# Attention phase: splitting of the transposed softmax shifts moved from GpSimd to VectorE, with new slots for the shift transposes and the sigmoid

A Trainium2 kernel in raw Bass, reviewed for correctness before it was run.

## The reference

~~~python
import numpy as np
import jax
import jax.numpy as jnp
def _softmax(x, axis=-1):
    return jax.nn.softmax(x, axis=axis)
def _gelu(x):
    return jax.nn.gelu(x, approximate=True)
def _silu(x):
    return jax.nn.silu(x)
def _sigmoid(x):
    return jax.nn.sigmoid(x)
def _layernorm(x, axis=-1, eps=1e-05):
    m = jnp.mean(x, axis=axis, keepdims=True)
    v = jnp.var(x, axis=axis, keepdims=True)
    return (x - m) / jnp.sqrt(v + eps)
def _scatter_add(tgt, idx, src, axis=0):
    return tgt.at[idx].add(src)
def _segment_sum(src, seg, n):
    return jax.ops.segment_sum(src, seg, n)
kernel_name = 'mk_recurrent_d2_jaxref_r8_ad037d'
def setup_inputs(seed: int=0):
    np.random.seed(seed)
    _w = jnp.asarray
    def _L0_attn_setup():
        import jax, jax.numpy as jnp
        import numpy as np
        import math
        N_EMBD = 128
        N_HEAD = 16
        HEAD = N_EMBD // N_HEAD
        LAMBDA_INIT = 0.8 - 0.6 * math.exp(-0.3 * (4 - 1))
        EPS = 1e-05
        key = jax.random.key(seed)
        ks = jax.random.split(key, 12)
        s = 1.0 / math.sqrt(N_EMBD)
        inp = {'x': jax.random.normal(ks[0], (2, 256, N_EMBD), dtype=jnp.float32), 'q1_w': jax.random.normal(ks[1], (N_EMBD, N_EMBD), dtype=jnp.float32) * s, 'q2_w': jax.random.normal(ks[2], (N_EMBD, N_EMBD), dtype=jnp.float32) * s, 'k1_w': jax.random.normal(ks[3], (N_EMBD, N_EMBD), dtype=jnp.float32) * s, 'k2_w': jax.random.normal(ks[4], (N_EMBD, N_EMBD), dtype=jnp.float32) * s, 'v_w': jax.random.normal(ks[5], (N_EMBD, 2 * N_EMBD), dtype=jnp.float32) * s, 'c_w': jax.random.normal(ks[6], (2 * N_EMBD, N_EMBD), dtype=jnp.float32) * (1.0 / math.sqrt(2 * N_EMBD)), 'lambda_q1': jax.random.normal(ks[7], (N_HEAD, HEAD), dtype=jnp.float32) * 0.1, 'lambda_k1': jax.random.normal(ks[8], (N_HEAD, HEAD), dtype=jnp.float32) * 0.1, 'lambda_q2': jax.random.normal(ks[9], (N_HEAD, HEAD), dtype=jnp.float32) * 0.1, 'lambda_k2': jax.random.normal(ks[10], (N_HEAD, HEAD), dtype=jnp.float32) * 0.1}
        return inp
    _L0_attn_in = _L0_attn_setup()
    def _L0_ffn_setup():
        import math
        import jax, jax.numpy as jnp
        import numpy as np
        B, S, D, H, E, K = (4, 256, 128, 512, 8, 2)
        CAPACITY_RATIO = 1.05
        key = jax.random.key(seed)
        k0, k1, k2, k3 = jax.random.split(key, 4)
        x = jax.random.normal(k0, (B, S, D), jnp.float32)
        Wg = jax.random.normal(k1, (D, E), jnp.float32) * 0.02
        W1 = jax.random.normal(k2, (E, D, H), jnp.float32) * 0.02
        b1 = jnp.zeros((E, H), jnp.float32)
        W2 = jax.random.normal(k3, (E, H, D), jnp.float32) * 0.02
        b2 = jnp.zeros((E, D), jnp.float32)
        return {'x': x, 'Wg': Wg, 'W1': W1, 'b1': b1, 'W2': W2, 'b2': b2}
    _L0_ffn_in = _L0_ffn_setup()
    def _L1_attn_setup():
        import jax, jax.numpy as jnp
        import numpy as np
        EMBED_DIM = 128
        NUM_HEADS = 16
        HEAD_DIM = EMBED_DIM // NUM_HEADS
        WINDOW = 128
        key = jax.random.key(seed)
        ks = jax.random.split(key, 9)
        B, T, C = (1, 256, EMBED_DIM)
        s = 1.0 / np.sqrt(C)
        inp = {'x': jax.random.normal(ks[0], (B, T, C), dtype=jnp.float32), 'wq': jax.random.normal(ks[1], (C, C), dtype=jnp.float32) * s, 'bq': jnp.zeros((C,), dtype=jnp.float32), 'wk': jax.random.normal(ks[2], (C, C), dtype=jnp.float32) * s, 'bk': jnp.zeros((C,), dtype=jnp.float32), 'wv': jax.random.normal(ks[3], (C, C), dtype=jnp.float32) * s, 'bv': jnp.zeros((C,), dtype=jnp.float32), 'wo': jax.random.normal(ks[4], (C, C), dtype=jnp.float32) * s, 'bo': jnp.zeros((C,), dtype=jnp.float32)}
        return inp
    _L1_attn_in = _L1_attn_setup()
    def _L1_ffn_setup():
        import jax, jax.numpy as jnp
        import numpy as np
        B, S, H = (4, 256, 128)
        D_FF = 4 * H
        NUM_EXPERTS = 8
        TOP_K = 2
        key = jax.random.key(seed)
        ks = jax.random.split(key, 6)
        scale = 0.02
        return {'hidden_states': jax.random.normal(ks[0], (B, S, H), dtype=jnp.float32), 'w_router': jax.random.normal(ks[1], (NUM_EXPERTS, H), dtype=jnp.float32) * scale, 'w1': jax.random.normal(ks[2], (NUM_EXPERTS, D_FF, H), dtype=jnp.float32) * scale, 'b1': jnp.zeros((NUM_EXPERTS, D_FF), dtype=jnp.float32), 'w2': jax.random.normal(ks[3], (NUM_EXPERTS, H, D_FF), dtype=jnp.float32) * scale, 'b2': jnp.zeros((NUM_EXPERTS, H), dtype=jnp.float32)}
    _L1_ffn_in = _L1_ffn_setup()
    _d = {'L0_attn_x': _L0_attn_in['x'], 'L0_attn_q1_w': _L0_attn_in['q1_w'], 'L0_attn_q2_w': _L0_attn_in['q2_w'], 'L0_attn_k1_w': _L0_attn_in['k1_w'], 'L0_attn_k2_w': _L0_attn_in['k2_w'], 'L0_attn_v_w': _L0_attn_in['v_w'], 'L0_attn_c_w': _L0_attn_in['c_w'], 'L0_attn_lambda_q1': _L0_attn_in['lambda_q1'], 'L0_attn_lambda_k1': _L0_attn_in['lambda_k1'], 'L0_attn_lambda_q2': _L0_attn_in['lambda_q2'], 'L0_attn_lambda_k2': _L0_attn_in['lambda_k2'], 'L0_ffn_Wg': _L0_ffn_in['Wg'], 'L0_ffn_W1': _L0_ffn_in['W1'], 'L0_ffn_b1': _L0_ffn_in['b1'], 'L0_ffn_W2': _L0_ffn_in['W2'], 'L0_ffn_b2': _L0_ffn_in['b2'], 'L1_attn_wq': _L1_attn_in['wq'], 'L1_attn_bq': _L1_attn_in['bq'], 'L1_attn_wk': _L1_attn_in['wk'], 'L1_attn_bk': _L1_attn_in['bk'], 'L1_attn_wv': _L1_attn_in['wv'], 'L1_attn_bv': _L1_attn_in['bv'], 'L1_attn_wo': _L1_attn_in['wo'], 'L1_attn_bo': _L1_attn_in['bo'], 'L1_ffn_w_router': _L1_ffn_in['w_router'], 'L1_ffn_w1': _L1_ffn_in['w1'], 'L1_ffn_b1': _L1_ffn_in['b1'], 'L1_ffn_w2': _L1_ffn_in['w2'], 'L1_ffn_b2': _L1_ffn_in['b2']}
    _x0 = _d['L0_attn_x']
    _d['L0_attn_x'] = jax.random.normal(jax.random.fold_in(jax.random.key(seed), 1), (16, 256, 128), dtype=_x0.dtype)
    del _x0
    return _d
def reference(L0_attn_x, L0_attn_q1_w, L0_attn_q2_w, L0_attn_k1_w, L0_attn_k2_w, L0_attn_v_w, L0_attn_c_w, L0_attn_lambda_q1, L0_attn_lambda_k1, L0_attn_lambda_q2, L0_attn_lambda_k2, L0_ffn_Wg, L0_ffn_W1, L0_ffn_b1, L0_ffn_W2, L0_ffn_b2, L1_attn_wq, L1_attn_bq, L1_attn_wk, L1_attn_bk, L1_attn_wv, L1_attn_bv, L1_attn_wo, L1_attn_bo, L1_ffn_w_router, L1_ffn_w1, L1_ffn_b1, L1_ffn_w2, L1_ffn_b2):
    def _L0_attn_ref(x, q1_w, q2_w, k1_w, k2_w, v_w, c_w, lambda_q1, lambda_k1, lambda_q2, lambda_k2):
        import jax, jax.numpy as jnp
        import numpy as np
        import math
        N_EMBD = 128
        N_HEAD = 16
        HEAD = N_EMBD // N_HEAD
        LAMBDA_INIT = 0.8 - 0.6 * math.exp(-0.3 * (4 - 1))
        EPS = 1e-05
        B, T, C = x.shape
        H, hs = (N_HEAD, HEAD)
        def heads(w, d):
            return (x @ w).reshape(B, T, H, d).transpose(0, 2, 1, 3)
        q1 = heads(q1_w, hs)
        q2 = heads(q2_w, hs)
        k1 = heads(k1_w, hs)
        k2 = heads(k2_w, hs)
        v = heads(v_w, 2 * hs)
        scale = 1.0 / math.sqrt(hs)
        causal = jnp.tril(jnp.ones((T, T), dtype=bool))
        neg = jnp.float32(-jnp.inf)
        att1 = jnp.einsum('bhqd,bhkd->bhqk', q1, k1) * scale
        att2 = jnp.einsum('bhqd,bhkd->bhqk', q2, k2) * scale
        att1 = jax.nn.softmax(jnp.where(causal, att1, neg), axis=-1)
        att2 = jax.nn.softmax(jnp.where(causal, att2, neg), axis=-1)
        lam1 = jnp.exp(jnp.sum(lambda_q1 * lambda_k1, axis=-1))
        lam2 = jnp.exp(jnp.sum(lambda_q2 * lambda_k2, axis=-1))
        lam = (lam1 - lam2 + LAMBDA_INIT)[None, :, None, None]
        att = att1 - lam * att2
        y = jnp.einsum('bhqk,bhkd->bhqd', att, v)
        mu = jnp.mean(y, axis=-1, keepdims=True)
        var = jnp.mean(jnp.square(y - mu), axis=-1, keepdims=True)
        y = (y - mu) / jnp.sqrt(var + EPS)
        y = y * (1.0 - LAMBDA_INIT)
        y = y.transpose(0, 2, 1, 3).reshape(B, T, 2 * C)
        return y @ c_w
    def _L0_ffn_ref(x, Wg, W1, b1, W2, b2):
        import math
        import jax, jax.numpy as jnp
        import numpy as np
        B, S, D, H, E, K = (4, 256, 128, 512, 8, 2)
        CAPACITY_RATIO = 1.05
        b, s, d = x.shape
        e = Wg.shape[1]
        n = b * s
        cap = int(math.ceil(n * K / e * CAPACITY_RATIO))
        xf = x.reshape(n, d)
        probs = jax.nn.softmax(xf @ Wg, axis=-1)
        topv, topi = jax.lax.top_k(probs, K)
        gates = topv / jnp.sum(topv, axis=-1, keepdims=True)
        eidx = topi.reshape(-1)
        oh = jax.nn.one_hot(eidx, e, dtype=jnp.int32)
        pos = jnp.sum(jnp.cumsum(oh, axis=0) * oh, axis=-1) - 1
        keep = pos < cap
        dest = jnp.where(keep, eidx * cap + pos, e * cap)
        xr = jnp.repeat(xf, K, axis=0)
        buf = jnp.zeros((e * cap + 1, d), x.dtype).at[dest].set(xr)
        expert_in = buf[:e * cap].reshape(e, cap, d)
        h = jax.nn.gelu(jnp.einsum('ecd,edh->ech', expert_in, W1) + b1[:, None, :])
        y = jnp.einsum('ech,ehd->ecd', h, W2) + b2[:, None, :]
        yf = jnp.concatenate([y.reshape(e * cap, d), jnp.zeros((1, d), y.dtype)], axis=0)
        gathered = yf[dest]
        w = (gates.reshape(-1) * keep.astype(gates.dtype))[:, None]
        out = (gathered * w).reshape(n, K, d).sum(axis=1).reshape(b, s, d)
        return out
    def _L1_attn_ref(x, wq, bq, wk, bk, wv, bv, wo, bo):
        import jax, jax.numpy as jnp
        import numpy as np
        EMBED_DIM = 128
        NUM_HEADS = 16
        HEAD_DIM = EMBED_DIM // NUM_HEADS
        WINDOW = 128
        B, T, C = x.shape
        H, D, W = (NUM_HEADS, HEAD_DIM, WINDOW)
        def proj(w, b):
            return (x @ w.T + b).reshape(B, T, H, D).transpose(0, 2, 1, 3)
        q = proj(wq, bq)
        k = proj(wk, bk)
        v = proj(wv, bv)
        idx = jnp.arange(T)[:, None] + jnp.arange(W)[None, :] - (W - 1)
        valid = idx >= 0
        idxc = jnp.clip(idx, 0, T - 1)
        kw = k[:, :, idxc]
        vw = v[:, :, idxc] * valid[None, None, :, :, None]
        scores = jnp.einsum('bhtd,bhtwd->bhtw', q, kw)
        scores = jnp.where(valid[None, None], scores, 0.0) / np.sqrt(D)
        attn = jax.nn.softmax(scores, axis=-1)
        ctx = jnp.einsum('bhtw,bhtwd->bhtd', attn, vw)
        out = ctx.transpose(0, 2, 1, 3).reshape(B, T, C)
        return out @ wo.T + bo
    def _L1_ffn_ref(hidden_states, w_router, w1, b1, w2, b2):
        import jax, jax.numpy as jnp
        import numpy as np
        B, S, H = (4, 256, 128)
        D_FF = 4 * H
        NUM_EXPERTS = 8
        TOP_K = 2
        Bc, Sc, Hc = hidden_states.shape
        E = w_router.shape[0]
        dtype = hidden_states.dtype
        router_logits = jnp.einsum('bsh,eh->bse', hidden_states, w_router)
        topk_values, topk_indices = jax.lax.top_k(router_logits, TOP_K)
        topk_weights = jax.nn.softmax(topk_values.astype(jnp.float32), axis=-1).astype(dtype)
        combine = jnp.sum(jax.nn.one_hot(topk_indices, E, dtype=dtype) * topk_weights[..., None], axis=-2)
        flat = hidden_states.reshape(-1, Hc)
        cw = combine.reshape(-1, E)
        mixed = jnp.zeros_like(flat)
        for e in range(E):
            h1 = jax.nn.gelu(flat @ w1[e].T + b1[e], approximate=False)
            mixed = mixed + cw[:, e:e + 1] * (h1 @ w2[e].T + b2[e])
        return mixed.reshape(Bc, Sc, Hc)
    x = L0_attn_x
    xn = _layernorm(x, axis=-1)
    s = _L0_attn_ref(xn, L0_attn_q1_w, L0_attn_q2_w, L0_attn_k1_w, L0_attn_k2_w, L0_attn_v_w, L0_attn_c_w, L0_attn_lambda_q1, L0_attn_lambda_k1, L0_attn_lambda_q2, L0_attn_lambda_k2)
    g = _silu(_L0_ffn_ref(xn, L0_ffn_Wg, L0_ffn_W1, L0_ffn_b1, L0_ffn_W2, L0_ffn_b2))
    x = x + s * g
    xn = _layernorm(x, axis=-1)
    s = _L1_attn_ref(xn, L1_attn_wq, L1_attn_bq, L1_attn_wk, L1_attn_bk, L1_attn_wv, L1_attn_bv, L1_attn_wo, L1_attn_bo)
    g = _silu(_L1_ffn_ref(xn, L1_ffn_w_router, L1_ffn_w1, L1_ffn_b1, L1_ffn_w2, L1_ffn_b2))
    x = x + s * g
    return x
_drawn_inputs = setup_inputs
def setup_inputs(seed=0):
    import zlib
    import numpy as np
    out = dict(_drawn_inputs(seed))
    spreads = {'L0_ffn_b1': (0.0, 0.8),
     'L0_ffn_b2': (0.0, 0.518),
     'L1_attn_bq': (0.0, 0.8),
     'L1_attn_bk': (0.0, 2.0),
     'L1_attn_bv': (0.0, 0.8),
     'L1_attn_bo': (0.0, 2.0),
     'L1_ffn_b1': (0.0, 0.8),
     'L1_ffn_b2': (0.0, 0.8)}
    factors = {'L0_attn_q1_w': 3.797,
     'L0_attn_q2_w': 6.199,
     'L0_attn_k1_w': 3.77,
     'L0_attn_k2_w': 6.173,
     'L0_attn_v_w': 3.144,
     'L0_attn_c_w': 3.125,
     'L0_attn_lambda_q1': 8.0,
     'L0_attn_lambda_k1': 8.0,
     'L0_attn_lambda_q2': 8.0,
     'L0_attn_lambda_k2': 8.0,
     'L0_ffn_Wg': 3.59,
     'L0_ffn_W1': 6.743,
     'L0_ffn_W2': 6.125,
     'L1_attn_wq': 8.0,
     'L1_attn_wk': 8.0,
     'L1_attn_wv': 8.0,
     'L1_attn_wo': 7.347,
     'L1_ffn_w_router': 7.532,
     'L1_ffn_w1': 8.0,
     'L1_ffn_w2': 8.0}
    for name, (base, spread) in spreads.items():
        noise = np.random.default_rng([zlib.crc32(name.encode()), seed]).standard_normal(out[name].shape)
        drawn = base * np.exp(spread * noise) if base else spread * noise
        out[name] = jnp.asarray(drawn.astype(out[name].dtype))
    for name, factor in factors.items():
        out[name] = (out[name] * factor).astype(out[name].dtype)
    return out
~~~

## The kernel before

This version passed the check below.

Parts that the change does not touch are left out, as marked.

~~~python
from contextlib import ExitStack
import math
import concourse.bass as bass
from concourse import mybir
ALU = mybir.AluOpType
ACT = mybir.ActivationFunctionType
AX = mybir.AxisListType
F32 = mybir.dt.float32
BF16 = mybir.dt.bfloat16
I32 = mybir.dt.int32
U32 = mybir.dt.uint32
P = 128
BATCH, SEQ, C = 16, 256, 128
NTOK = BATCH * SEQ
NT = NTOK // P
QB = SEQ // P
HEADS = 16
HD = C // HEADS
EXPERTS, HIDDEN, TOPK = 8, 512, 2
HB = HIDDEN // P
CAP = int(math.ceil(NTOK * TOPK / EXPERTS * 1.05))
LAMBDA_INIT = 0.8 - 0.6 * math.exp(-0.3 * (4 - 1))
EPS = 1e-5
SCALE = 1.0 / math.sqrt(HD)
MASKED = -1.0e30
BELOW = -3.0e38
TILES = NTOK * TOPK // P + EXPERTS
Q_PIECE = (0, 0, 0, 1, 1, 2)
K_PIECE = (0, 1, 2, 0, 1, 0)
RUNS = ((0, 3), (3, 2), (5, 1))
SHIFT_ROW = len(Q_PIECE) * HD
NPIECE = 3
class Resident:
    pass
def build_constants(nc, R, D):
    with ExitStack() as ctx:
        sb = lambda name, shape, dt=F32: ctx.enter_context(nc.sbuf_tensor(f"const_{name}", shape, dt))
# ... lines 38 to 40 left out
        loads = ctx.enter_context(nc.semaphore("const_loads"))
        lam_loads = ctx.enter_context(nc.semaphore("lam_loads"))
        filled = ctx.enter_context(nc.semaphore("const_filled"))
        cut = ctx.enter_context(nc.semaphore("const_cut"))
        lam_chain = ctx.enter_context(nc.semaphore("lam_chain"))
        lam_exp = ctx.enter_context(nc.semaphore("lam_exp"))
        lam_row = ctx.enter_context(nc.semaphore("lam_row"))
        lam_spread = ctx.enter_context(nc.semaphore("lam_spread"))
        ones_rows = ctx.enter_context(nc.semaphore("ones_rows"))
        zero_tile_ready = ctx.enter_context(nc.semaphore("zero_tile_ready"))
# ... lines 51 to 83 left out
        @block.gpsimd
        def _(pool):
            nc.gpsimd.memset(R.xn[:, 0, :], 0.0).then_inc(zero_tile_ready, 1)
            nc.gpsimd.memset(R.ident[:], 0.0).then_inc(filled, 1)
            nc.gpsimd.memset(R.ones[:], 1.0).then_inc(filled, 1)
            nc.gpsimd.memset(R.before[:], 1.0).then_inc(filled, 1)
            nc.gpsimd.memset(m32[:], 0.0).then_inc(filled, 1)
            pool.wait_ge(filled, 4)
            nc.gpsimd.affine_select(out=R.ident[:], in_=R.ident[:], compare_op=ALU.not_equal, fill=1.0, base=0,
                                    pattern=[[-1, P]], channel_multiplier=1).then_inc(cut, 1)
# ... lines 94 to 101 left out
            nc.gpsimd.affine_select(out=m32[:, 3, :], in_=m32[:, 3, :], compare_op=ALU.is_gt, fill=MASKED, base=0,
                                    pattern=[[-1, P]], channel_multiplier=1).then_inc(cut, 1)
            pool.wait_ge(cut, 6)
            nc.gpsimd.tensor_copy(R.ident_bf[:], R.ident[:])
            D0q, D0k, Wq, Wk = (m32[:, i, :] for i in range(4))
# ... lines 107 to 117 left out
            nc.gpsimd.iota(R.outside[:], [[0, 1]], base=P - 1, channel_multiplier=-1, allow_small_or_imprecise_dtypes=True).then_inc(cut, 1)
            pool.wait_ge(cut, 7)
            nc.gpsimd.tensor_scalar(R.no_outside[:], R.outside[:], 0.5, BELOW, ALU.is_lt, ALU.mult)
        @block.vector
        def _(dve):
# ... lines 123 to 135 left out
            dve.wait_ge(lam_exp, 1)
            nc.vector.tensor_tensor(lam_row_t[0:1, :], lam_sum[0:1, 0, :], lam_sum[0:1, 1, :], ALU.subtract).then_inc(lam_chain, 1)
            dve.wait_ge(lam_chain, 5)
            nc.vector.tensor_scalar(lam_row_t[0:1, :], lam_row_t[0:1, :], LAMBDA_INIT, None, ALU.add).then_inc(lam_row, 1)
# ... lines 140 to 150 left out
def build_layernorm(nc, R, layer):
    CH = 4
    TC = NT // CH
    with ExitStack() as ctx:
        sem = lambda name: ctx.enter_context(nc.semaphore(f"ln{layer}_{name}"))
        sb = lambda name, shape: ctx.enter_context(nc.sbuf_tensor(f"ln{layer}_{name}", shape, F32))
# ... lines 157 to 169 left out
        def _(dve):
# ... lines 171 to 175 left out
            def mean_of(c):
                link(nc.vector.tensor_reduce(total[:, cs[c]], R.x[:, cs[c], :], AX.X, ALU.add))
                link(nc.vector.tensor_scalar(mean[:, cs[c]], total[:, cs[c]], 1.0 / C, None, ALU.mult))
                nc.vector.tensor_tensor(xn[:, cs[c], :], R.x[:, cs[c], :], wide(mean[:, cs[c]]), ALU.subtract).then_inc(centred, 1)
            def variance(c):
                dve.wait_ge(squared, c + 1)
# ... lines 182 to 202 left out
        @block.gpsimd
        def _(pool):
            nc.gpsimd.memset(half[:], -0.5).then_inc(half_ready, 1)
            pool.wait_ge(half_ready, 1)
            for c in range(CH):
                pool.wait_ge(var_ready, c + 1)
                nc.gpsimd.tensor_tensor(rstd[:, cs[c]], var[:, cs[c]], half[:], ALU.pow).then_inc(rstd_ready, 1)
        @block.tensor
# ... lines 211 to 218 left out
def build_router(nc, R, layer):
    E = EXPERTS
    with ExitStack() as ctx:
        sem = lambda name: ctx.enter_context(nc.semaphore(f"rt{layer}_{name}"))
        sb = lambda name, shape: ctx.enter_context(nc.sbuf_tensor(f"rt{layer}_{name}", shape, F32))
# ... lines 224 to 263 left out
        def _(dve):
# ... lines 265 to 280 left out
            nc.vector.tensor_tensor(chosen[:], onehot[0][:], onehot[1][:], ALU.add).then_inc(chosen_ready, 1)
            nc.vector.tensor_tensor(gap[:], best[:, 1, :], best[:, 0, :], ALU.subtract).then_inc(gap_ready, 1)
            link(nc.vector.memset(ones[:], 1.0))
            dve.wait_ge(counted, 1)
# ... lines 285 to 320 left out
def build_experts(nc, R, D, layer):
    gelu = ACT.Gelu if layer else ACT.Gelu_apprx_tanh
    W1, W2, B1, B2 = 0, HIDDEN, HIDDEN + HB * C, HIDDEN + HB * C + HB
    WIDTH = B2 + C
    DEPTH = 4
    with ExitStack() as ctx:
        sem = lambda name: ctx.enter_context(nc.semaphore(f"ex{layer}_{name}"))
        sb = lambda name, shape, dt=F32: ctx.enter_context(nc.sbuf_tensor(f"ex{layer}_{name}", shape, dt))
# ... lines 329 to 367 left out
        def at(j, r, ahead):
            turn, q = j + (r + ahead) // DEPTH, (r + ahead) % DEPTH
            if isinstance(turn, int) and not 0 <= turn < TILES // DEPTH:
                return None
            return turn, q, turn * DEPTH + q
        @block.gpsimd
        def _(pool):
            def body(j):
                for q in range(DEPTH):
                    lone_wait(pool, staged, j * DEPTH + (q + 1))
                    for k in range(TOPK):
                        nc.gpsimd.indirect_dma_start(D["list_in"], bass.IndirectOffsetOnAxis(slots[q][k][:], 0),
                                                     rows[q][:], None).then_inc(scattered[q], 16)
            dispatch(pool, body)
        @block.sync
        def _(sp):
# ... lines 384 to 394 left out
            for t in range(2):
                sp.dma_start(rows[t][:], D["list_in"][t * P:(t + 1) * P, :]).then_inc(loaded[t], 16)
            def body(j, r):
                tile = at(j, r, 5)
                if tile:
                    turn, q, t = tile
                    lone_wait(sp, turned, t - (DEPTH - 1))
                    sp.dma_start(rows[q][:], D["list_in"][bass.ds(t * P, P), :]).then_inc(loaded[q], 16)
                tile = at(j, r, -1)
                if tile:
# ... lines 405 to 411 left out
        def _(pe):
            def body(j, r):
                tile = at(j, r, 2)
                if tile:
                    turn, q, t = tile
                    lone_wait(pe, loaded[q], turn * 16 + 16)
                    wait(pe, turned_out, t - 1)
                    nc.tensor.transpose(turn_ps[q % 2][:, 0:P], rows[q][:], R.ident[:]).then_inc(turned, 1)
                tile = at(j, r, 1)
                if tile:
# ... lines 422 to 452 left out
        def _(dve):
            def stage(j):
                for q in range(DEPTH):
                    lone_wait(dve, scattered[q], j * (16 * TOPK))
                    nc.vector.tensor_copy(rows[q][:], R.xn[:, bass.ds(j * DEPTH + q, 1), :].rearrange("p o c -> p (o c)"))
                    for k in range(TOPK):
                        last = nc.vector.tensor_copy(slots[q][k][:], R.slot[:, bass.ds(j * DEPTH + q, 1), k])
# ... lines 460 to 468 left out
                    nc.vector.tensor_copy(w[q][:], weights[:, bass.ds(e, 1), :].rearrange("p o w -> p (o w)"))
                    dve.wait_ge(turned, t + 1)
                    nc.vector.tensor_copy(rowsT[q % 2][:], turn_ps[q % 2][:, 0:P]).then_inc(turned_out, 1)
                tile = at(j, r, 0)
                if tile:
                    turn, q, t = tile
                    lone_wait(dve, stored[q], turn * 16)
                    dve.wait_ge(down, t + 1)
                    nc.vector.tensor_tensor(result[q][:], out_ps[q % 2][:, 0:C], w[q][:, B2:WIDTH], ALU.add).then_inc(result_ready, 1)
            schedule(dve, body)
def build_attention(nc, R, D, layer):
    A = 2 if layer == 0 else 1
    T = 2 * A
    VD = HD * (2 if layer == 0 else 1)
    VW = 32
    STRIPS = P // VW
    DV = HEADS * VD
    DB = DV // P
    UNITS = 6 * A
    BANKS = 2 * UNITS
    GROUPS = 2 * A
    LOADS = (len(RUNS) * 2 + 1) * 16
    LAST = BATCH - 1
    if layer == 0:
        ORDER = (("turn10", 2), ("turn11", 2), ("qk0", 3), ("qk1", 4), ("v", 5), ("turn00", 8), ("turn01", 8),
                 ("shift", 9), ("rows", 10), ("out", 11))
        DIVIDE = {3: 1, 9: 0}
        SIGMOID = 8
    else:
        ORDER = (("qk0", 0), ("qk1", 1), ("turn00", 2), ("turn01", 2), ("v", 3), ("shift", 4), ("rows", 4), ("out", 5))
        DIVIDE = {3: 0}
        SIGMOID = 4
    SLOT = dict(ORDER)
    NAMES = [n for n, _ in ORDER]
    USES = len(NAMES)
    LEAD = {n: (3 * n // 2, 3 * n // 2 + 1) if n % 2 == 0 else (3 * n // 2 + 1,) for n in range(UNITS * 2 // 3)}
    LAST_LEAD = max(LEAD)
    def has(step, name):
        if not isinstance(step, int):
            return True
        if name.startswith("qk"):
            return step + 2 <= LAST
        if name in ("v", "shift", "maxima"):
            return 0 <= step + 1 <= LAST
        if name in ("rows", "out", "last", f"turn{A - 1}0", f"turn{A - 1}1"):
            return 0 <= step - 1 <= LAST
        return 0 <= step <= LAST
    FIRST_FULL = 2
    def use(step, name):
        if isinstance(step, int):
            before = sum(has(t, n) for t in range(-2, step) for n in NAMES)
            return before + sum(has(step, n) for n in NAMES[:NAMES.index(name)])
        return step * USES + (use(FIRST_FULL, NAMES[0]) - FIRST_FULL * USES + NAMES.index(name))
    with ExitStack() as ctx:
        sem = lambda name: ctx.enter_context(nc.semaphore(f"at{layer}_{name}"))
        def sb(name, shape, dt=F32):
            return ctx.enter_context(nc.sbuf_tensor(f"at{layer}_{name}", shape, dt))
# ... lines 526 to 529 left out
        maxima = sb("maxima", [P, QB, A * HEADS])
        shift = [sb(f"shift{p}", [P, QB, A * HEADS]) for p in range(2)]
        shift_t = sb("shift_t", [A * HEADS, SEQ])
        shift_r = sb("shift_r", [A * HEADS, SEQ])
        shift_p = sb("shift_p", [A * HEADS, NPIECE, SEQ], BF16)
        probs = sb("probs", [P, 2, 3, 1024])
        weighed_t = sb("weighed_t", [P, A, GROUPS // A, 2, SEQ])
# ... lines 537 to 555 left out
        xb_ready = sem("xb_ready")
        g_full, g_free = sem("g_full"), sem("g_free")
        split_chain = sem("split_chain")
        pieces_ready = sem("pieces_ready")
# ... lines 560 to 562 left out
        shift_ready = sem("shift_ready")
        shift_chain = sem("shift_chain")
        shift_p_ready = sem("shift_p_ready")
        shift_out, shift_in = sem("shift_out"), sem("shift_in")
        t_full, t_free = sem("t_full"), sem("t_free")
# ... lines 568 to 587 left out
        G = [R.ps[:, i, :] for i in range(2)]
        s_bank, t_bank = ([R.ps[:, 2 * u + i, :] for i in range(2)] for u in (1, 2))
        Y = [R.ps[:, 6 + i, :].rearrange("p (f s) -> p f s", f=2) for i in range(2)]
        scr, mscr = D["scratch_pieces"], D["scratch_shift"]
        def bank_of(step, name):
            return G[use(step if isinstance(step, int) else FIRST_FULL, name) % 2]
        def wait(eng, s, value):
            if not (isinstance(value, int) and value <= 0):
                eng.wait_ge(s, value)
        def lone_wait(eng, s, value):
            if not (isinstance(value, int) and value <= 0):
                eng.wait_ge(s, value)
                eng.sem_inc(passed, 1)
        def schedule(eng, body):
            for step in (-2, -1, 0, 1):
                body(step, step % 4)
            with eng.Fori(0, (LAST - 3) // 4) as j:
                for r in range(4):
                    body(j * 4 + (FIRST_FULL + r), (FIRST_FULL + r) % 4)
            for step in range(LAST - 1, LAST + 2):
                body(step, step % 4)
        def stack_of(r, a, tensor):
            return stack[r % 2][:, 2 * (r // 2 % 2 if layer else a) + tensor]
        @block.gpsimd
        def _(pool):
            def copy_tokens(b, p):
                nc.gpsimd.tensor_copy(xb[p][:], R.xnT[:, bass.ds(b * SEQ, SEQ)]).then_inc(xb_ready, 1)
            def split_shift(step, b):
                pool.wait_ge(g_free, use(step, "shift") + 1)
                nc.gpsimd.tensor_tensor(shift_r[:], shift_t[:], shift_p[:, 0, :], ALU.subtract).then_inc(shift_chain, 1)
                lone_wait(pool, shift_chain, b * 2 + 1)
                nc.gpsimd.tensor_copy(shift_p[:, 1, :], shift_r[:]).then_inc(shift_chain, 1)
                pool.wait_ge(shift_chain, b * 2 + 2)
                nc.gpsimd.tensor_tensor(shift_p[:, 2, :], shift_r[:], shift_p[:, 1, :], ALU.subtract).then_inc(shift_p_ready, 1)
            def head_norm(b):
                LINKS = 5 + 2 * 4
                n = [0]
                def link(ins):
                    n[0] += 1
                    ins.then_inc(norm_chain, 1)
                    lone_wait(pool, norm_chain, b * LINKS + n[0])
                y0, y1, sqv = (t[:].rearrange("p q h d -> p (q h) d") for t in (*y, sq))
                wide = lambda a: a.unsqueeze(2).broadcast_to([P, QB * HEADS, VD])
                def add_up(values):
                    w = VD // 2
                    while w:
                        dst = sqv[:, :, 0:w] if w > 1 else stat[:].unsqueeze(2)
                        link(nc.gpsimd.tensor_tensor(dst, values[:, :, 0:w], values[:, :, w:2 * w], ALU.add))
                        values, w = sqv, w // 2
                lone_wait(pool, divided, b * A + A)
                link(nc.gpsimd.tensor_tensor(y0, y0, y1, ALU.subtract))
                add_up(y0)
                link(nc.gpsimd.tensor_scalar(stat[:], stat[:], 1.0 / VD, None, ALU.mult))
                link(nc.gpsimd.tensor_tensor(y0, y0, wide(stat[:]), ALU.subtract))
                link(nc.gpsimd.tensor_tensor(sqv, y0, y0, ALU.mult))
                add_up(sqv)
                k2 = (1.0 - LAMBDA_INIT) ** -2
                link(nc.gpsimd.tensor_scalar(stat[:], stat[:], k2 / VD, k2 * EPS, ALU.mult, ALU.add))
                assert n[0] == LINKS
                nc.gpsimd.tensor_tensor(rstd[:], stat[:], half[:], ALU.pow).then_inc(rstd_ready, 1)
                lone_wait(pool, rstd_ready, b + 1)
                nc.gpsimd.tensor_tensor(out_rows[:].rearrange("p q (h d) -> p (q h) d", d=VD), y0, wide(rstd[:]), ALU.mult).then_inc(rows_ready, 1)
            def fetch_ffn(b):
                nc.gpsimd.tensor_copy(slot[:].rearrange("p (t k) -> p t k", k=TOPK), R.slot[:, bass.ds(b * QB, QB), :]).then_inc(slot_ready, 1)
                lone_wait(pool, slot_ready, b + 1)
                for t in range(QB):
                    for k in range(TOPK):
# ... lines 655 to 657 left out
            def mix_ffn(b):
                lone_wait(pool, gathered, (b + 1) * (16 * QB * TOPK))
                for t in range(QB):
                    for k in range(TOPK):
                        coef = R.gate[:, bass.ds(b * QB + t, 1), k].broadcast_to([P, C])
                        nc.gpsimd.tensor_tensor(chosen_y[t][k][:], chosen_y[t][k][:], coef, ALU.mult).then_inc(mix_chain, 1)
                lone_wait(pool, mix_chain, b * 6 + 4)
                for t in range(QB):
                    nc.gpsimd.tensor_tensor(ffn[:, t, :], chosen_y[t][0][:], chosen_y[t][1][:], ALU.add).then_inc(mix_chain, 1)
                lone_wait(pool, mix_chain, b * 6 + 6)
                pool.sem_inc(ffn_ready, 1)
            def gate(step, b):
                tiles = bass.ds(b * QB, QB)
                lone_wait(pool, g_free, use(step, "out") + 1)
                nc.gpsimd.tensor_tensor(s_rows[:], s_rows[:], ffn[:], ALU.mult).then_inc(times_g, 1)
                lone_wait(pool, silu_ready, b + 1)
                lone_wait(pool, times_g, b * 2 + 1)
                nc.gpsimd.tensor_tensor(s_rows[:], s_rows[:], silu[:], ALU.mult).then_inc(times_g, 1)
                lone_wait(pool, times_g, b * 2 + 2)
                nc.gpsimd.tensor_tensor(R.x[:, tiles, :], R.x[:, tiles, :], s_rows[:], ALU.add).then_inc(gated, 1)
            if layer == 0:
                nc.gpsimd.memset(half[:], -0.5).then_inc(half_ready, 1)
                pool.wait_ge(half_ready, 1)
            for vt in v:
                nc.gpsimd.memset(vt[:], 0.0).then_inc(v_clear, 1)
            pool.wait_ge(v_clear, 2)
            for vt in v:
                nc.gpsimd.memset(vt[:, :, :, VD:VD + 1], 1.0).then_inc(v_ones, 1)
            def body(step, r):
                if has(step, "qk0"):
                    copy_tokens(step + 2, r % 2)
                if has(step, "out"):
                    mix_ffn(step - 1)
                if has(step, "now"):
                    fetch_ffn(step)
                if has(step, "rows") and layer == 0:
                    head_norm(step - 1)
                if has(step, "shift"):
                    split_shift(step, step + 1)
                if has(step, "out"):
                    gate(step, step - 1)
            schedule(pool, body)
        @block.sync
        def _(sp):
            def store_pieces(b):
                for a in range(A):
                    lone_wait(sp, stacked[a], b * LOADS)
                lone_wait(sp, pieces_ready, b + 1)
                sp.dma_start(scr.rearrange("t c p s -> p t c s")[:, 0:T], pieces[:]).then_inc(pieces_out, 16)
            def fill_stack(step, b, r, a):
                lone_wait(sp, pieces_out, b * 16 + 16)
                lone_wait(sp, t_full, step * BANKS if layer else step * BANKS + 12 * (a + 1))
                for tensor, which in enumerate((Q_PIECE, K_PIECE)):
                    for first, n in RUNS:
                        piece = scr[2 * a + tensor, which[first]]
                        src = bass.AP(piece.tensor, piece.offset, [[C * SEQ if tensor else 0, n], [HEADS * SEQ, HD], [1, HEADS * SEQ]])
                        sp.dma_start(stack_of(r, a, tensor)[first * HD:(first + n) * HD].rearrange("r h s -> r (h s)"), src).then_inc(stacked[a], 16)
                sp.dma_start(stack_of(r, a, 0)[SHIFT_ROW:SHIFT_ROW + NPIECE],
                             D["zeros"].rearrange("p (h t) -> p h t", h=HEADS)).then_inc(stacked[a], 16)
            def fill_shift(b, r):
                lone_wait(sp, shift_in, b * (16 * A))
                lone_wait(sp, shift_p_ready, b + 1)
                sp.dma_start(mscr[0:A * HEADS], shift_p[:]).then_inc(shift_out, 16)
                lone_wait(sp, shift_out, b * 16 + 16)
                for a in range(A):
# ... lines 723 to 727 left out
            def body(step, r):
                if has(step, "qk0"):
                    store_pieces(step + 2)
                    fill_stack(step, step + 2, r + 2, 0)
                if has(step, "shift"):
                    fill_shift(step + 1, r + 1)
                if has(step, "qk0") and layer == 0:
                    fill_stack(step, step + 2, r + 2, 1)
                if has(step, "out") and layer == 1:
                    store(step - 1)
            schedule(sp, body)
# ... lines 739 to 742 left out
        def _(pe):
            def general(step, name):
                lone_wait(pe, g_free, use(step, name) - 1)
                return bank_of(step, name)
            def project_qk(step, b, p, i):
# ... lines 748 to 783 left out
            def scores(b, batch_r, n, i):
                g, part = divmod(n, 3)
                a, group = divmod(g, 2)
                q, k = (stack_of(batch_r, a, tensor) for tensor in range(2))
                if n == 0 and i == 0:
                    pe.wait_ge(shift_in, b * (16 * A) + 16 * A)
                lone_wait(pe, t_free, b * BANKS + (2 * n + i - 1))
# ... lines 791 to 837 left out
            def project_out(step):
                bank = general(step, "out")
                lone_wait(pe, g_free, use(step, "rows") + 1)
                for qb in range(QB):
                    for db in range(DB):
# ... lines 843 to 848 left out
            def general_use(step, r, name):
# ... lines 850 to 853 left out
                elif name.startswith("turn"):
                    a = int(name[4])
                    turn_weighed(step, step - 1 if a == A - 1 else step, a, int(name[5]))
                elif name == "shift":
                    turn_shift(step, step + 1, 1 - r % 2)
                elif name == "rows":
                    turn_rows(step, step - 1)
                else:
                    project_out(step)
            def body(step, r):
                par = r % 2
                for n in range(UNITS):
                    lead = [(m, i) for m in LEAD.get(n, ()) for i in range(2)] if has(step, "maxima") else []
                    for i in range(2):
                        before = len(lead) // 2 if len(lead) == 2 else 1 if i == 0 else 2
                        for m, bank in lead[0:before] if i == 0 else lead[1:1 + before]:
                            scores_for_max(step + 1, r + 1, m, bank)
                        if has(step, "now"):
                            scores(step, r, n, i)
                    for m, bank in lead[3:4]:
                        scores_for_max(step + 1, r + 1, m, bank)
                    if n < 2 and has(step, "last"):
                        weigh(step - 1, 1 - par, GROUPS - 1, n)
                    if has(step, "now") and n >= 3 and n % 3 < 2:
                        weigh(step, par, n // 3 - 1, n % 3)
                    for name in NAMES:
                        if has(step, name) and n == SLOT[name]:
                            general_use(step, r, name)
            schedule(pe, body)
        @block.scalar
        def _(act):
            act.wait_ge(v_ones, 2)
            def copy_qk(step, b, i):
                if i == 0:
                    lone_wait(act, pieces_out, b * 16)
                bank = bank_of(step, f"qk{i}")
                act.wait_ge(g_full, use(step, f"qk{i}") + 1)
                if layer:
                    nc.scalar.activation(whole[:, i, :], bank[:, 0:SEQ], ACT.Identity, bias=R.bqk[:, i:i + 1])
                    nc.scalar.activation(pieces[:, i, 0, :], bank[:, 0:SEQ], ACT.Identity, bias=R.bqk[:, i:i + 1]).then_inc(g_free, 1)
                else:
                    src = bank.rearrange("p (t s) -> p t s", t=A)
                    nc.scalar.copy(whole[:, A * i:A * i + A, :], src)
                    nc.scalar.copy(pieces[:, A * i:A * i + A, 0, :], src).then_inc(g_free, 1)
            def copy_v(step, p):
                lone_wait(act, weighed, step * (2 * GROUPS))
                act.wait_ge(g_full, use(step, "v") + 1)
                nc.scalar.copy(v[p][:, :, :, 0:VD], bank_of(step, "v")[:, 0:QB * DV].rearrange("p (k h d) -> p k h d", k=QB, d=VD)).then_inc(g_free, 1)
            def exp(b, n):
                if n % 3 == 0:
# ... lines 904 to 910 left out
            def copy_rows(step):
                act.wait_ge(g_full, use(step, "rows") + 1)
                nc.scalar.copy(yT[:].rearrange("p b s -> p (b s)"), bank_of(step, "rows")[:, 0:DB * SEQ]).then_inc(g_free, 1)
            def copy_turned(step, b, a, qb):
                if qb == 0:
                    lone_wait(act, divided, (b - 1) * A + a + 1)
                act.wait_ge(g_full, use(step, f"turn{a}{qb}") + 1)
                nc.scalar.copy(weighed_q[:, a, qb, :, :], bank_of(step, f"turn{a}{qb}").rearrange("p (h d) -> p h d", d=VW)[:, :, 0:VD + 1]).then_inc(g_free, 1)
            def copy_shift(step, b, p):
                lone_wait(act, shift_out, b * 16)
                act.wait_ge(g_full, use(step, "shift") + 1)
                src = bank_of(step, "shift")[0:A * HEADS, 0:SEQ]
                nc.scalar.copy(shift_t[:], src)
                nc.scalar.copy(shift_p[:, 0, :], src).then_inc(g_free, 1)
                if layer:
                    lone_wait(act, divided, b - 1)
                    nc.scalar.activation(zero_exp[p][:], shift[p][:, 0, :], ACT.Exp, scale=SCALE).then_inc(zero_ready, 1)
            def copy_out(step, b):
                act.wait_ge(g_full, use(step, "out") + 1)
                nc.scalar.copy(s_rows[:], bank_of(step, "out")[:, 0:QB * C].rearrange("p (t c) -> p t c", t=QB)).then_inc(g_free, 1)
            def general_use(step, r, name):
                if name.startswith("qk"):
# ... lines 933 to 935 left out
                elif name.startswith("turn"):
                    a = int(name[4])
                    copy_turned(step, step - 1 if a == A - 1 else step, a, int(name[5]))
                elif name == "shift":
                    copy_shift(step, step + 1, 1 - r % 2)
                elif name == "rows":
                    copy_rows(step)
                else:
                    copy_out(step, step - 1)
            def body(step, r):
                for n in range(UNITS):
                    if has(step, "now"):
                        exp(step, n)
                    if has(step, "out") and n == SIGMOID - 1:
                        exp_ffn(step - 1)
                    for name in NAMES:
                        if has(step, name) and n == SLOT[name]:
                            general_use(step, r, name)
            schedule(act, body)
        @block.vector
        def _(dve):
            def split(step, b):
                dve.wait_ge(g_free, use(step, "qk1") + 1)
                nc.vector.tensor_tensor(whole[:], whole[:], pieces[:, :, 0, :], ALU.subtract).then_inc(split_chain, 1)
                dve.wait_ge(split_chain, b * 2 + 1)
                nc.vector.tensor_copy(pieces[:, :, 1, :], whole[:]).then_inc(split_chain, 1)
                dve.wait_ge(split_chain, b * 2 + 2)
                nc.vector.tensor_tensor(pieces[:, :, 2, :], whole[:], pieces[:, :, 1, :], ALU.subtract).then_inc(pieces_ready, 1)
            def search(b, n):
                a, r = divmod(n, 6)
                late = int(r >= 2)
                heads = 4 // (late + 1)
                for i in range(2):
                    h0 = a * HEADS + (2 * (r - 2 * late) + i) * heads
                    dve.wait_ge(s_full, b * BANKS + (2 * n + i + 1))
                    nc.vector.tensor_reduce(maxima[:, late, h0:h0 + heads], s_bank[i].rearrange("p (m k) -> p m k", k=P * (late + 1)),
                                            AX.X, ALU.max).then_inc(s_free, 1)
            def negate(b, p):
                dve.wait_ge(s_free, b * BANKS + BANKS)
                if layer:
                    nc.vector.tensor_scalar(maxima[:, 0, :], maxima[:, 0, :], R.no_outside[:, 0:1], None, ALU.max).then_inc(max_ready, 1)
                    dve.wait_ge(max_ready, b + 1)
                nc.vector.tensor_scalar(shift[p][:], maxima[:], -1.0, None, ALU.mult).then_inc(shift_ready, 1)
            def copy_weighed(b, g):
                dve.wait_ge(weighed, b * (2 * GROUPS) + 2 * (g + 1))
                nc.vector.tensor_copy(weighed_t[:, g // 2, g % 2, :, :], Y[g % 2]).then_inc(y_free, 1)
            def sigmoid(b):
                dve.wait_ge(silu_exp, b + 1)
                nc.vector.tensor_scalar(silu[:], silu[:], 1.0, None, ALU.add).then_inc(silu_chain, 1)
                dve.wait_ge(silu_chain, b + 1)
                nc.vector.reciprocal(silu[:], silu[:]).then_inc(silu_ready, 1)
            def divide(step, b, p, a):
                LINKS = 3
                n = [1 if layer == 0 and a else 0]
                def link(ins):
                    n[0] += 1
                    ins.then_inc(div_chain, 1)
                    dve.wait_ge(div_chain, b * LINKS + n[0])
                wide = lambda a: a.unsqueeze(3).broadcast_to([P, QB, HEADS, VD])
                w, rsum = weighed_q[:, a], rsum_all[:, a]
                dve.wait_ge(g_free, use(step, f"turn{a}1") + 1)
                if layer == 0:
                    link(nc.vector.reciprocal(rsum, w[:, :, :, VD]))
                    if a == 0:
                        wait(dve, rows_ready, b)
                    else:
                        link(nc.vector.tensor_tensor(rsum, rsum, R.lam[:].unsqueeze(1).broadcast_to([P, QB, HEADS]), ALU.mult))
                    nc.vector.tensor_tensor(y[a][:], w[:, :, :, 0:VD], wide(rsum), ALU.mult).then_inc(divided, 1)
                else:
                    dve.wait_ge(zero_ready, b + 1)
                    nc.vector.scalar_tensor_tensor(out=rsum[:, 0, :], in0=zero_exp[p][:], scalar=R.outside[:, 0:1], in1=w[:, 0, :, VD],
                                                   op0=ALU.mult, op1=ALU.add).then_inc(div_chain, 1)
                    n[0] += 1
                    link(nc.vector.tensor_copy(rsum[:, 1, :], w[:, 1, :, VD]))
                    link(nc.vector.reciprocal(rsum, rsum))
                    nc.vector.tensor_tensor(out_rows[:].rearrange("p q (h d) -> p q h d", d=VD), w[:, :, :, 0:VD], wide(rsum), ALU.mult).then_inc(divided, 1)
                assert n[0] == (LINKS if a == A - 1 else 1)
            def body(step, r):
                par = r % 2
                for n in range(UNITS):
                    if has(step, "maxima"):
                        for m in LEAD.get(n, ()):
                            search(step + 1, m)
                        if n == LAST_LEAD:
                            negate(step + 1, 1 - par)
                    if n == 1 and has(step, "last"):
                        copy_weighed(step - 1, GROUPS - 1)
                    if has(step, "now") and n >= 3 and n % 3 == 1:
                        copy_weighed(step, n // 3 - 1)
                    if n in DIVIDE:
                        a = DIVIDE[n]
                        if has(step, f"turn{a}1"):
                            late = a == A - 1
                            divide(step, step - 1 if late else step, 1 - par if late else par, a)
                    if has(step, "qk1") and n == SLOT["qk1"] + 1:
                        split(step, step + 2)
                    if has(step, "out") and n == SIGMOID:
                        sigmoid(step - 1)
            schedule(dve, body)
def build(nc, D):
    D["list_in"] = nc.dram_tensor("list_in", (TILES * P, C), F32).ap()
    D["list_out"] = nc.dram_tensor("list_out", (TILES * P, C), F32).ap()
    D["scratch_pieces"] = nc.dram_tensor("scratch_pieces", (4, NPIECE, C, SEQ), BF16).ap()
    D["scratch_shift"] = nc.dram_tensor("scratch_shift", (2 * HEADS, NPIECE, SEQ), BF16).ap()
    D["zeros"] = nc.dram_tensor("zeros", (NPIECE, HEADS * SEQ), BF16).ap()
    with ExitStack() as ctx:
        def sb(name, shape, dt=F32):
            return ctx.enter_context(nc.sbuf_tensor(name, shape, dt))
        R = Resident()
        R.ps = ctx.enter_context(nc.psum_tensor("ps", [P, 8, 512], F32))
        R.passed = ctx.enter_context(nc.semaphore("passed"))
# ... lines 1047 to 1079 left out
def kernel(**inputs):
# ... lines 1081 to 1101 left out
    for name, a in laid.items():
        a = _np.ascontiguousarray(a)
        arrays[f"in_{name}"] = a
        D[name] = nc.dram_tensor(f"in_{name}", a.shape, _mybir.dt.from_np(a.dtype), kind="ExternalInput").ap()
    out = nc.dram_tensor("out_dram", (BATCH, SEQ, C), F32, kind="ExternalOutput").ap()
# ... lines 1107 to 1111 left out
~~~

## The change

The split of the transposed softmax shift into three bf16 pieces leaves GpSimd, where it queued behind the head norm, and becomes three VectorE instructions. In layer 0 the shift's transpose moves ahead of the `turn00`/`turn01` transposes to slot 8, right after `negate` has run, so the pieces reach the scratch DMA earlier. The sigmoid step moves later in both layers to make room on VectorE. GpSimd keeps the token copies, the FFN fetch and mix, the head norm and the gate.

~~~diff
--- before.py
+++ after.py
@@ -489,16 +489,16 @@
     GROUPS = 2 * A
     LOADS = (len(RUNS) * 2 + 1) * 16
     LAST = BATCH - 1
     if layer == 0:
-        ORDER = (("turn10", 2), ("turn11", 2), ("qk0", 3), ("qk1", 4), ("v", 5), ("turn00", 8), ("turn01", 8),
-                 ("shift", 9), ("rows", 10), ("out", 11))
+        ORDER = (("turn10", 2), ("turn11", 2), ("qk0", 3), ("qk1", 4), ("v", 5), ("shift", 8),
+                 ("turn00", 8), ("turn01", 8), ("rows", 10), ("out", 11))
         DIVIDE = {3: 1, 9: 0}
-        SIGMOID = 8
+        SIGMOID = 10
     else:
         ORDER = (("qk0", 0), ("qk1", 1), ("turn00", 2), ("turn01", 2), ("v", 3), ("shift", 4), ("rows", 4), ("out", 5))
         DIVIDE = {3: 0}
-        SIGMOID = 4
+        SIGMOID = 5
     SLOT = dict(ORDER)
     NAMES = [n for n, _ in ORDER]
     USES = len(NAMES)
     LEAD = {n: (3 * n // 2, 3 * n // 2 + 1) if n % 2 == 0 else (3 * n // 2 + 1,) for n in range(UNITS * 2 // 3)}
@@ -611,15 +611,8 @@
         @block.gpsimd
         def _(pool):
             def copy_tokens(b, p):
                 nc.gpsimd.tensor_copy(xb[p][:], R.xnT[:, bass.ds(b * SEQ, SEQ)]).then_inc(xb_ready, 1)
-            def split_shift(step, b):
-                pool.wait_ge(g_free, use(step, "shift") + 1)
-                nc.gpsimd.tensor_tensor(shift_r[:], shift_t[:], shift_p[:, 0, :], ALU.subtract).then_inc(shift_chain, 1)
-                lone_wait(pool, shift_chain, b * 2 + 1)
-                nc.gpsimd.tensor_copy(shift_p[:, 1, :], shift_r[:]).then_inc(shift_chain, 1)
-                pool.wait_ge(shift_chain, b * 2 + 2)
-                nc.gpsimd.tensor_tensor(shift_p[:, 2, :], shift_r[:], shift_p[:, 1, :], ALU.subtract).then_inc(shift_p_ready, 1)
             def head_norm(b):
                 LINKS = 5 + 2 * 4
                 n = [0]
                 def link(ins):
@@ -691,10 +684,8 @@
                 if has(step, "now"):
                     fetch_ffn(step)
                 if has(step, "rows") and layer == 0:
                     head_norm(step - 1)
-                if has(step, "shift"):
-                    split_shift(step, step + 1)
                 if has(step, "out"):
                     gate(step, step - 1)
             schedule(pool, body)
         @block.sync
@@ -975,8 +966,15 @@
                 if layer:
                     nc.vector.tensor_scalar(maxima[:, 0, :], maxima[:, 0, :], R.no_outside[:, 0:1], None, ALU.max).then_inc(max_ready, 1)
                     dve.wait_ge(max_ready, b + 1)
                 nc.vector.tensor_scalar(shift[p][:], maxima[:], -1.0, None, ALU.mult).then_inc(shift_ready, 1)
+            def split_shift(step, b):
+                dve.wait_ge(g_free, use(step, "shift") + 1)
+                nc.vector.tensor_tensor(shift_r[:], shift_t[:], shift_p[:, 0, :], ALU.subtract).then_inc(shift_chain, 1)
+                dve.wait_ge(shift_chain, b * 2 + 1)
+                nc.vector.tensor_copy(shift_p[:, 1, :], shift_r[:]).then_inc(shift_chain, 1)
+                dve.wait_ge(shift_chain, b * 2 + 2)
+                nc.vector.tensor_tensor(shift_p[:, 2, :], shift_r[:], shift_p[:, 1, :], ALU.subtract).then_inc(shift_p_ready, 1)
             def copy_weighed(b, g):
                 dve.wait_ge(weighed, b * (2 * GROUPS) + 2 * (g + 1))
                 nc.vector.tensor_copy(weighed_t[:, g // 2, g % 2, :, :], Y[g % 2]).then_inc(y_free, 1)
             def sigmoid(b):
@@ -1017,8 +1015,10 @@
                         for m in LEAD.get(n, ()):
                             search(step + 1, m)
                         if n == LAST_LEAD:
                             negate(step + 1, 1 - par)
+                    if has(step, "shift") and n == SLOT["shift"]:
+                        split_shift(step, step + 1)
                     if n == 1 and has(step, "last"):
                         copy_weighed(step - 1, GROUPS - 1)
                     if has(step, "now") and n >= 3 and n % 3 == 1:
                         copy_weighed(step, n // 3 - 1)
~~~

## The check

The check is the build for the chip, then a run in the instruction-level simulator with its race detector on. The run must end, and the outputs must be finite and agree with the reference within bounds. The ways it can end:

A. it passes
B. a data race: two accesses to the same memory (SBUF, PSUM or DRAM) that nothing orders, a PSUM bank conflict among them
C. a semaphore race: a wait that different increments can meet, or an increment or clear that is not ordered with a wait and can change what the wait sees
D. deadlock or hang: instructions wait on each other for ever, whether the build finds the cycle, the simulator stops, or the run times out
E. NaN or inf turns up in an output or on the way
F. wrong values: finite, but they differ from the reference by more than the check allows
G. a read of memory that was never written or still holds another tile's data, or an access out of bounds
H. the build refuses the kernel: no space, an operand or instruction that the hardware rules do not allow, or a check of the builder such as low-precision accumulation
I. the chip stops the program with an error

## The review, before the run

**Split buffers (`shift_t`, `shift_r`, `shift_p`).** ACT's `copy_shift` waits `shift_out` at b*16, so the DMA of batch b-1 has finished reading `shift_p`, and every split op of b-1 came before that DMA. VectorE then waits `g_free` at `use(step, "shift") + 1`. The two read-after-write links wait `shift_chain` at 2b+1 and 2b+2, against two increments per batch from one engine. `shift_p_ready` rises once per batch and SP waits b+1. The dtypes match the existing `split` on VectorE. Safe.

**Use numbering and G banks.** Layer 0 slots are now 2,2,3,4,5,8,8,8,10,11. They do not decrease in `NAMES` order, and PE and ACT both walk `NAMES`. `USES` stays 10 (8 in layer 1), so bank parity in the loop holds. `g_free` is raised by ACT alone. Safe.

**Deadlock.** `negate` runs at n=7 in layer 0 (n=3 in layer 1), before the shift slot. VectorE then waits at n=8 (n=4) for ACT's `copy_shift`. That needs the PE transpose and scores up to that unit, and none of these needs VectorE work placed after `split_shift`. In layer 1, `copy_shift` waits `divided`, which VectorE raises at n=3. The sigmoid at n=10 (n=5) follows `exp_ffn` at n=9 (n=4) and is inside `UNITS`. No cycle found.

**`s_rows`, `silu`.** `exp_ffn` needs the batch's mixed FFN result, which Pool produces after the previous `gate`. It still comes before `copy_out` on ACT. Safe.

**What Pool's removed wait also ordered: `xb`.** This is the place that deserves the least trust. `copy_tokens` has no wait of its own: `nc.gpsimd.tensor_copy(xb[p][:], R.xnT[:, bass.ds(b * SEQ, SEQ)]).then_inc(xb_ready, 1)`. There are two buffers, chosen by `r % 2`, so batch b overwrites batch b-2. `xb_ready` only tells the reader that data has arrived. Nothing in `copy_tokens` tells Pool that PE has finished reading.

In steady state the protection is `gate`, which waits `g_free` at `use(step, "out") + 1`, after that step's q, k and v uses. But `has(step, "out")` needs step >= 1. Before the change, `split_shift` in steps -1 and 0 supplied the missing wait.

Layer 0 uses, counted out:
- Step -2: qk0, qk1 are uses 0 and 1.
- Step -1: qk0, qk1, v, shift are 2 to 5. The old Pool waited `g_free >= 6` here.
- Step 0: qk0, qk1, v, shift, turn00, turn01 are 6 to 11. The old Pool waited `g_free >= 12` here.
- Step 1: ten uses, 12 to 21. `gate` waits `g_free >= 22`.

After the change Pool runs `copy_tokens(0)` into `xb[0]`, `copy_tokens(1)` into `xb[1]`, then at step 0 `copy_tokens(2)` into `xb[0]`. No wait lies between them: steps -2 and -1 have neither "now", "rows" nor "out". PE's batch-0 projection at step -2 reads `xb[0]`, and the v projection at step -1 probably does too (its body is among the parts left out). Nothing orders those reads before the overwrite.

At step 1, `copy_tokens(3)` overwrites `xb[1]` in the same way. The waits in `fetch_ffn(0)` that are shown concern only `slot_ready`, not PE. From step 2 on, `gate(1, 0)` covers it. Layer 1 has the same hole: `split_shift` waited 6 and 10 in steps -1 and 0, and the first Pool wait on `g_free` is now 18.

The engines run independent streams, as the Trainium skill's "Trainium Architecture — The Big Picture" says, so only a semaphore can hold Pool back. Its copies are short while batch 0 still has to pass through PE, so batch 0 could also be projected from batch 2's tokens. The race detector should report the unordered PE read and Pool write first.

**Numerics, space, rules.** The arithmetic is unchanged, there are no new buffers, and all new VectorE operands are in SBUF starting at the same partition. Safe.

Chances: A 4%, B 89%, C 2%, D 2%, E 0.5%, F 1.5%, G 0.5%, H 0.4%, I 0.1%.
Forecast: B

## The result

The version failed with a data race.

~~~text
RaceCondition: Single-core race (core 0)
WRITE(at0_xb0) without proper synchronization with prior op WRITE(at0_xb0) which is Pool instruction #119, but this WRITE is only synchronized with Pool instructions through #116.
Prior Instruction I-1834 :  PL TensorCopy out=[dt.float32@at0_xb0_set:[[256, 128], [1, 256]]] in=[dt.float32@xnT_set:[[4096, 128], [1, 256]]]  update:S[at0_xb_ready]++1
Current Instruction I-1836 :  PL TensorCopy out=[dt.float32@at0_xb0_set:[[256, 128], [1, 256]]] in=[dt.float32@xnT_set+512:[[4096, 128], [1, 256]]]  update:S[at0_xb_ready]++1
~~~

## The repair

A later version passed the same check. Against the failing version:

~~~diff
--- before.py
+++ after.py
@@ -604,19 +604,21 @@
             with eng.Fori(0, (LAST - 3) // 4) as j:
                 for r in range(4):
                     body(j * 4 + (FIRST_FULL + r), (FIRST_FULL + r) % 4)
             for step in range(LAST - 1, LAST + 2):
                 body(step, step % 4)
         def stack_of(r, a, tensor):
             return stack[r % 2][:, 2 * (r // 2 % 2 if layer else a) + tensor]
         @block.gpsimd
         def _(pool):
-            def copy_tokens(b, p):
+            def copy_tokens(step, b, p):
+                if not isinstance(step, int) or step >= 0:
+                    lone_wait(pool, g_full, use(step - 1, "v") + 1)
                 nc.gpsimd.tensor_copy(xb[p][:], R.xnT[:, bass.ds(b * SEQ, SEQ)]).then_inc(xb_ready, 1)
             def head_norm(b):
                 LINKS = 5 + 2 * 4
                 n = [0]
                 def link(ins):
                     n[0] += 1
                     ins.then_inc(norm_chain, 1)
                     lone_wait(pool, norm_chain, b * LINKS + n[0])
                 y0, y1, sqv = (t[:].rearrange("p q h d -> p (q h) d") for t in (*y, sq))
@@ -672,19 +674,19 @@
                 nc.gpsimd.memset(half[:], -0.5).then_inc(half_ready, 1)
                 pool.wait_ge(half_ready, 1)
             for vt in v:
                 nc.gpsimd.memset(vt[:], 0.0).then_inc(v_clear, 1)
             pool.wait_ge(v_clear, 2)
             for vt in v:
                 nc.gpsimd.memset(vt[:, :, :, VD:VD + 1], 1.0).then_inc(v_ones, 1)
             def body(step, r):
                 if has(step, "qk0"):
-                    copy_tokens(step + 2, r % 2)
+                    copy_tokens(step, step + 2, r % 2)
                 if has(step, "out"):
                     mix_ffn(step - 1)
                 if has(step, "now"):
                     fetch_ffn(step)
                 if has(step, "rows") and layer == 0:
                     head_norm(step - 1)
                 if has(step, "out"):
                     gate(step, step - 1)
             schedule(pool, body)
~~~

## Why

**The fault.** The change took the whole shift split off GpSimd, including its first line, `pool.wait_ge(g_free, use(step, "shift") + 1)`. That wait also held `copy_tokens` back, which has no wait of its own: `nc.gpsimd.tensor_copy(xb[p][:], R.xnT[:, bass.ds(b * SEQ, SEQ)]).then_inc(xb_ready, 1)`. With `r % 2` choosing between two buffers, batch 2 is written over batch 0 and batch 3 over batch 1.

**Before the change.** In layer 0, step -2 has uses 0 and 1, and step -1 has qk0, qk1, v and shift as uses 2 to 5. At the end of step -1 Pool waited for `g_free` to reach 6. ACT raises `g_free` only after PE has filled the banks. The v use of batch 0 lies below that count, so the wait placed the copy of batch 2 after the projections of batch 0. At step 0 the old wait for 12 did the same for batch 3.

**After the change.** The Pool body does nothing in steps -2 and -1 except `copy_tokens`, because "now", "rows" and "out" all need a later step. The copies of batches 0, 1 and 2 therefore follow each other with no wait between them. The first Pool wait on `g_free` that remains is in `gate` at step 1, for 22.

**The message.** The current write reads `xnT_set+512`, which is 2 * `SEQ`, so it is `copy_tokens` of batch 2. The prior write reads offset 0, so it is the copy of batch 0. Both write `at0_xb0`.

The last Pool wait before them is `pool.wait_ge(v_clear, 2)`. After the second memset that it covers come two memsets of ones and then the first copy. That copy is the third instruction after #116, which is #119, so the count fits.

The checker thus objects to two Pool writes, because Pool has waited on nothing that shows the first copy as finished. The old `g_free` wait gave that order through PE and ACT, provided PE waits on `xb_ready` (its projection bodies are left out). The `shift_chain` waits that left Pool with it, on Pool instructions issued after the copies of batches 0 and 1, would have ordered this pair too if the checker takes one Pool completion to cover the earlier ones, as its "through #116" suggests; they say nothing of the PE read.

**The repair.** `lone_wait(pool, g_full, use(step - 1, "v") + 1)`, for every step from 0 on, puts the lost order in `copy_tokens` itself. At step 0 `use(-1, "v")` is 4, so Pool waits for 5. At step 1 `use(0, "v")` is 8, so it waits for 9.

The v use of step s-1 belongs to batch s, the batch whose buffer step s overwrites. Its qk uses came one step earlier, at step s-2. A completed v projection therefore means that PE has finished with the buffer, as far as the printed schedule shows, and that the earlier copy had landed. This is a cure, not a silencing: the wait counts the progress of the reader, and it orders both the reported pair and the PE read.

The `step` parameter in the signature and at the call only supplies the wait's argument and the `if` that leaves the wait out before step 0. From step 2 on the wait repeats what `gate` of the previous step already gives, since "out" comes after "v" in `NAMES`. The slot order, `SIGMOID` and the VectorE split stay as in the failing version, and the repaired version passed with them, so they were not the cause.

**Not settled.** The run stopped at the first report. Whether the detector would also name the PE read, the copy of batch 3 or layer 1 was not run.

## On a chip

The reported pair alone looks harmless, since by the GPSIMD Engine Reference of the Trainium skill each core serves its own partitions and starts an instruction only after finishing its share of the one before. The same missing wait could still do harm, because engines run independently ("Trainium Architecture — The Big Picture"): PE could project batch 0 from batch 2's tokens and give wrong values. This rests on those pages and on the code; no chip run is shown.

## The review in hindsight

The forecast and the cause were right. The deciding step was to ask what else the removed wait had ordered, and then to count it out: "No wait lies between them: steps -2 and -1 have neither "now", "rows" nor "out"." That named the very pair of copies in the message, batch 0 and batch 2 into `xb[0]`.

One step was off: "The race detector should report the unordered PE read and Pool write first." It considered only the cross-engine pair. The checker named the two Pool writes themselves. The code hinted at this: the Pool stream waits even between its own dependent instructions, as with `pool.wait_ge(v_clear, 2)` between the two sets of memsets and `lone_wait(pool, norm_chain, b * LINKS + n[0])` in the head norm. The message shows that here two Pool writes of one buffer counted as unordered when no wait between them showed the first one done.

## What to carry to other kernels

When work moves from one engine to another, list every wait that leaves the old engine's stream, and ask which later instructions there relied on it, including ones that touch unrelated buffers. Check the prologue trips separately: a wait that covers the steady state may not have run yet when a double buffer is first reused. A producer that overwrites a rotating buffer is safer with its own wait on the last reader's count, and where that reader itself waited for the earlier write, the wait can also order two writes by the same engine, which the race detector checked here for GpSimd.
